# Per-head softmax division moved from the Pool engine into the Vector engine's attention-output read

A Trainium2 kernel in raw Bass, reviewed for correctness before it was run.

## The reference

~~~python
import numpy as np
import jax
import jax.numpy as jnp
def _softmax(x, axis=-1):
    return jax.nn.softmax(x, axis=axis)
def _gelu(x):
    return jax.nn.gelu(x, approximate=True)
def _silu(x):
    return jax.nn.silu(x)
def _sigmoid(x):
    return jax.nn.sigmoid(x)
def _layernorm(x, axis=-1, eps=1e-05):
    m = jnp.mean(x, axis=axis, keepdims=True)
    v = jnp.var(x, axis=axis, keepdims=True)
    return (x - m) / jnp.sqrt(v + eps)
def _scatter_add(tgt, idx, src, axis=0):
    return tgt.at[idx].add(src)
def _segment_sum(src, seg, n):
    return jax.ops.segment_sum(src, seg, n)
kernel_name = 'mk_cond_seq_d2_seqx_r2_1871d7'
def setup_inputs(seed: int=0):
    np.random.seed(seed)
    _w = jnp.asarray
    def _rec_inputs():
        import jax
        import jax.numpy as jnp
        _rk = jax.random.key(seed)
        x = 1.648e-05 + 1 * jax.random.normal(jax.random.fold_in(_rk, 1), (8, 512, 576), jnp.float32)
        _lenS = 512 - jax.random.randint(jax.random.fold_in(_rk, 7), (8,), 0, max(1, 512 // 4) + 1, jnp.int32)
        _lenS2 = 512 - jax.random.randint(jax.random.fold_in(_rk, 8), (8,), 0, max(1, 512 // 4) + 1, jnp.int32)
        cond_1152 = 0.00914911 + 1.00357 * jax.random.normal(jax.random.fold_in(_rk, 11), (8, 576), jnp.float32)
        return (x, cond_1152)
    x, cond_1152 = _rec_inputs()
    def _L0_cond_setup():
        import jax, jax.numpy as jnp
        import numpy as np
        B, L, C = (8, 512, 576)
        H = 16
        D = C // H
        FF = int(C * 4.0)
        EPS = 1e-06
        def _layernorm(x):
            mu = jnp.mean(x, axis=-1, keepdims=True)
            var = jnp.mean(jnp.square(x - mu), axis=-1, keepdims=True)
            return (x - mu) * jax.lax.rsqrt(var + EPS)
        def _modulate(x, shift, scale):
            return x * (1.0 + scale) + shift
        def _attention(h, W_qkv, b_qkv, W_proj, b_proj):
            b, l, c = h.shape
            qkv = h @ W_qkv + b_qkv
            qkv = qkv.reshape(b, l, 3, H, D)
            q, k, v = (qkv[:, :, 0], qkv[:, :, 1], qkv[:, :, 2])
            scale = D ** (-0.5)
            scores = jnp.einsum('blhd,bmhd->bhlm', q * scale, k)
            attn = jax.nn.softmax(scores, axis=-1)
            o = jnp.einsum('bhlm,bmhd->blhd', attn, v).reshape(b, l, c)
            return o @ W_proj + b_proj
        key = jax.random.key(seed)
        ks = jax.random.split(key, 12)
        s = 0.02
        return {'x': jax.random.normal(ks[0], (B, L, C), jnp.float32), 'c': jax.random.normal(ks[1], (B, 1, C), jnp.float32), 'W_qkv': jax.random.normal(ks[2], (C, 3 * C), jnp.float32) * s, 'b_qkv': jnp.zeros((3 * C,), jnp.float32), 'W_proj': jax.random.normal(ks[3], (C, C), jnp.float32) * s, 'b_proj': jnp.zeros((C,), jnp.float32), 'W_fc1': jax.random.normal(ks[4], (C, FF), jnp.float32) * s, 'b_fc1': jnp.zeros((FF,), jnp.float32), 'W_fc2': jax.random.normal(ks[5], (FF, C), jnp.float32) * s, 'b_fc2': jnp.zeros((C,), jnp.float32), 'W_ada': jax.random.normal(ks[6], (C, 6 * C), jnp.float32) * s, 'b_ada': jnp.zeros((6 * C,), jnp.float32)}
    _L0_cond_all = _L0_cond_setup()
    _L0_cond_in = {k: v for k, v in _L0_cond_all.items() if k in ('W_qkv', 'b_qkv', 'W_proj', 'b_proj', 'W_fc1', 'b_fc1', 'W_fc2', 'b_fc2', 'W_ada', 'b_ada')}
    del _L0_cond_all
    def _L1_cond_setup():
        import jax, jax.numpy as jnp
        import numpy as np
        from jax.scipy.linalg import expm
        N, D, COND_DIM = (576, 64, 576)
        B, T = (16, 512)
        def _rotation(cond, W, b):
            v = jax.nn.silu(cond) @ W.T + b
            iu, ju = jnp.triu_indices(D, k=1)
            A = jnp.zeros((cond.shape[0], D, D), dtype=v.dtype)
            A = A.at[:, iu, ju].set(v).at[:, ju, iu].set(-v)
            return expm(A)
        key = jax.random.key(seed)
        k1, k2, k3, k4, k5 = jax.random.split(key, 5)
        x = jax.random.normal(k1, (B, T, N), dtype=jnp.float32)
        cond = jax.random.normal(k2, (B, COND_DIM), dtype=jnp.float32)
        P = jax.random.normal(k3, (N, D), dtype=jnp.float32)
        n_skew = D * (D - 1) // 2
        bound = 1.0 / np.sqrt(COND_DIM)
        W = jax.random.uniform(k4, (n_skew, COND_DIM), minval=-bound, maxval=bound, dtype=jnp.float32)
        b = jax.random.uniform(k5, (n_skew,), minval=-bound, maxval=bound, dtype=jnp.float32)
        return {'x': x, 'cond': cond, 'P': P, 'W': W, 'b': b}
    _L1_cond_all = _L1_cond_setup()
    _L1_cond_in = {k: v for k, v in _L1_cond_all.items() if k in ('P', 'W', 'b')}
    del _L1_cond_all
    return {'x': x, 'cond_1152': cond_1152, 'L0_cond_W_qkv': _L0_cond_in['W_qkv'], 'L0_cond_b_qkv': _L0_cond_in['b_qkv'], 'L0_cond_W_proj': _L0_cond_in['W_proj'], 'L0_cond_b_proj': _L0_cond_in['b_proj'], 'L0_cond_W_fc1': _L0_cond_in['W_fc1'], 'L0_cond_b_fc1': _L0_cond_in['b_fc1'], 'L0_cond_W_fc2': _L0_cond_in['W_fc2'], 'L0_cond_b_fc2': _L0_cond_in['b_fc2'], 'L0_cond_W_ada': _L0_cond_in['W_ada'], 'L0_cond_b_ada': _L0_cond_in['b_ada'], 'L1_cond_P': _L1_cond_in['P'], 'L1_cond_W': _L1_cond_in['W'], 'L1_cond_b': _L1_cond_in['b']}
def reference(x, cond_1152, L0_cond_W_qkv, L0_cond_b_qkv, L0_cond_W_proj, L0_cond_b_proj, L0_cond_W_fc1, L0_cond_b_fc1, L0_cond_W_fc2, L0_cond_b_fc2, L0_cond_W_ada, L0_cond_b_ada, L1_cond_P, L1_cond_W, L1_cond_b):
    import jax
    import jax.numpy as jnp
    def _L0_cond_ref(x, c, W_qkv, b_qkv, W_proj, b_proj, W_fc1, b_fc1, W_fc2, b_fc2, W_ada, b_ada):
        import jax, jax.numpy as jnp
        import numpy as np
        B, L, C = (8, 512, 576)
        H = 16
        D = C // H
        FF = int(C * 4.0)
        EPS = 1e-06
        def _layernorm(x):
            mu = jnp.mean(x, axis=-1, keepdims=True)
            var = jnp.mean(jnp.square(x - mu), axis=-1, keepdims=True)
            return (x - mu) * jax.lax.rsqrt(var + EPS)
        def _modulate(x, shift, scale):
            return x * (1.0 + scale) + shift
        def _attention(h, W_qkv, b_qkv, W_proj, b_proj):
            b, l, c = h.shape
            qkv = h @ W_qkv + b_qkv
            qkv = qkv.reshape(b, l, 3, H, D)
            q, k, v = (qkv[:, :, 0], qkv[:, :, 1], qkv[:, :, 2])
            scale = D ** (-0.5)
            scores = jnp.einsum('blhd,bmhd->bhlm', q * scale, k)
            attn = jax.nn.softmax(scores, axis=-1)
            o = jnp.einsum('bhlm,bmhd->blhd', attn, v).reshape(b, l, c)
            return o @ W_proj + b_proj
        ada = jax.nn.silu(c) @ W_ada + b_ada
        shift_msa, scale_msa, gate_msa, shift_mlp, scale_mlp, gate_mlp = jnp.split(ada, 6, axis=-1)
        h = _modulate(_layernorm(x), shift_msa, scale_msa)
        x = x + gate_msa * _attention(h, W_qkv, b_qkv, W_proj, b_proj)
        h = _modulate(_layernorm(x), shift_mlp, scale_mlp)
        mlp = jax.nn.gelu(h @ W_fc1 + b_fc1, approximate=True) @ W_fc2 + b_fc2
        x = x + gate_mlp * mlp
        return x
    def _L1_cond_ref(x, cond, P, W, b):
        import jax, jax.numpy as jnp
        import numpy as np
        from jax.scipy.linalg import expm
        N, D, COND_DIM = (576, 64, 576)
        B, T = (16, 512)
        def _rotation(cond, W, b):
            v = jax.nn.silu(cond) @ W.T + b
            iu, ju = jnp.triu_indices(D, k=1)
            A = jnp.zeros((cond.shape[0], D, D), dtype=v.dtype)
            A = A.at[:, iu, ju].set(v).at[:, ju, iu].set(-v)
            return expm(A)
        U, _ = jnp.linalg.qr(P)
        R = _rotation(cond, W, b)
        z = jnp.einsum('btn,nd->btd', x, U)
        z_rot = jnp.einsum('btd,bde->bte', z, R)
        x_rot = x + jnp.einsum('btd,nd->btn', z_rot - z, U)
        return x_rot
    x = _L0_cond_ref(x, cond_1152[:, None, :], L0_cond_W_qkv, L0_cond_b_qkv, L0_cond_W_proj, L0_cond_b_proj, L0_cond_W_fc1, L0_cond_b_fc1, L0_cond_W_fc2, L0_cond_b_fc2, L0_cond_W_ada, L0_cond_b_ada)
    x = _L1_cond_ref(x, cond_1152, L1_cond_P, L1_cond_W, L1_cond_b)
    return x
_drawn_inputs = setup_inputs
def setup_inputs(seed=0):
    import zlib
    import numpy as np
    out = dict(_drawn_inputs(seed))
    spreads = {'L0_cond_b_qkv': (0.0, 0.594),
     'L0_cond_b_proj': (0.0, 0.1),
     'L0_cond_b_fc1': (0.0, 0.44),
     'L0_cond_b_fc2': (0.0, 0.273),
     'L0_cond_b_ada': (0.0, 0.1)}
    factors = {}
    for name, (base, spread) in spreads.items():
        noise = np.random.default_rng([zlib.crc32(name.encode()), seed]).standard_normal(out[name].shape)
        drawn = base * np.exp(spread * noise) if base else spread * noise
        out[name] = jnp.asarray(drawn.astype(out[name].dtype))
    for name, factor in factors.items():
        out[name] = (out[name] * factor).astype(out[name].dtype)
    return out
~~~

## The kernel before

This version passed the check below.

Parts that the change does not touch are left out, as marked.

~~~python
import concourse.bass as bass
import numpy as np
from concourse import mybir
from contextlib import ExitStack
BATCH, TOKENS, C = 8, 512, 576
HEADS = 16
HD = C // HEADS
FF = 4 * C
RANK = 64
PAR = 128
KT = 4
REM = C - KT * PAR
HALF = C // 2
TT = TOKENS // PAR
LN_EPS = 1e-6
SCALE = float(HD) ** -0.5
SQUARINGS = 16
TAYLOR = [1.0]
for _n in range(1, 13):
    TAYLOR.append(TAYLOR[-1] / _n)
W_PARTS, A_PARTS = 2 * KT + 1, 2 * KT + 2
PASSES = []
# ... lines 23 to 25 left out
QK_COLS = 2 * C
QK_TILES = QK_COLS // PAR
RING = 4
STACK = 3 * HD
MROW = STACK
# ... lines 31 to 39 left out
MOVES = {(s, p): 0 for s in range(RING) for p in range(2)}
MOVES_AFTER = []
# ... lines 42 to 47 left out
SLOTS = TT * HEADS
EARLY_QK = 3
FIRST_SLOT = [(0, ("v", 1, 0)), (2, ("v", 1, 1)), (4, ("qk", 3)), (6, ("v", 1, 2)), (7, ("tr", 0)), (9, ("p", 0, 0)),
# ... lines 51 to 55 left out
IN_ONE_SLOT = [("v", 1, 2), ("v", 1, 3), ("p", 0, 1), ("p", 1, 0), ("p", 2, 0), ("p", 2, 1)]
TR_SLOT = [_n for _n, _u in FIRST_SLOT if _u[0] == "tr"]
assert all(_n % TT == TT - 1 for _n in TR_SLOT)
MAX_LEAD = 10
STAT_SLOT, INVERT_SLOT, NORM_SLOT = 36, 39, 40
LOAD_SLOT, RESIDUAL_SLOT = 32, 48
EARLY = 5
EARLY_SLOT = 28
ACT_LAG, DVE_LAG = 1, 1
ELIM_SLOT = {TT * _h: _h for _h in range(HEADS)}
def shift(unit):
# ... lines 67 to 69 left out
    return 1 if early else 0
def is_there(b, n):
    return not isinstance(b, int) or 0 <= b * SLOTS + n < BATCH * SLOTS
PARTS_AT = {n: [] for n in range(SLOTS)}
ENDS_AT = {n: [] for n in range(-2, SLOTS)}
# ... lines 75 to 83 left out
G_ALL = _uses
# ... lines 85 to 90 left out
G_SHIFT = G_TABLE[1, FIRST_SLOT[0][1]] - G_ALL
assert G_ALL % 2 == 0 and G_SHIFT % 2 == 0
for _it in range(0, BATCH):
    for _n, _u in FIRST_SLOT:
        if (_it, _u) in G_TABLE and (_it > 0 or shift(_u) > 0):
            assert G_TABLE[_it, _u] == _it * G_ALL + G_SHIFT + POS[_u]
def g_use(it, unit):
    return G_TABLE[it, unit] if isinstance(it, int) else it * G_ALL + (G_SHIFT + POS[unit])
def g_bank(it, unit):
    return (G_TABLE[it, unit] if isinstance(it, int) else POS[unit]) % 2
def build(nc, x, cond_t, w_ada, b_ada, w_qk, b_qk, w_v, b_v, w_proj, b_proj, w_fc1, b_fc1, w_fc2,
          b_fc2, p_cols, p_rows, w_rot, ada_d, x1_d, rot_d, e_d, out):
    fp32, fp32r = mybir.dt.float32, mybir.dt.float32r
    ALU, ACT, AX = mybir.AluOpType, mybir.ActivationFunctionType, mybir.AxisListType
    ADD_ALL = bass.bass_isa.ReduceOp.add
    every = ExitStack()
    def sem(name):
        return every.enter_context(nc.semaphore(name))
    def sb(ctx, name, shape, dt=fp32):
        return ctx.enter_context(nc.sbuf_tensor(name, shape, dt))
# ... lines 111 to 114 left out
    with every:
        PB = [every.enter_context(nc.psum_tensor(f"bank{i}", [PAR, 512], fp32)) for i in range(8)]
# ... lines 117 to 161 left out
        ADA_CHUNKS = [(i, min(512, 6 * C - i)) for i in range(0, 6 * C, 512)]
        SPLITS = [(w_qk, wqk, QK_COLS), (w_v, wv, C), (w_proj, wp, C)]
        STAGES = [(src, dst, n, t) for src, dst, n in SPLITS for t in range(KT + 1)]
        PROJ = 2 * (KT + 1)
        xb = x.rearrange("b (t p) c -> b p t c", p=PAR)
        def load_x(engine, b):
            engine.dma_start(xln[:, :, :].unsqueeze(1), xb[bass.ds(b, 1)].rearrange("o p t c -> p o t c")).then_inc(x_in, 16)
        def statistics(dve, b, tt):
            if tt == 0:
# ... lines 171 to 321 left out
        hT = sb(acts, "hT", [PAR, A_PARTS, TOKENS], fp32r)
        vv = sb(acts, "vv", [PAR, TT, HEADS, 2 * HD + 1], fp32r)
        qkhi = [sb(acts, f"qkhi{i}", [PAR, TOKENS], fp32r) for i in range(2)]
        qklo = [sb(acts, f"qklo{i}", [PAR, TOKENS], fp32r) for i in range(2)]
# ... lines 326 to 331 left out
        plo = [sb(acts, f"plo{i}", [PAR, TOKENS], fp32r) for i in range(2)]
        ots = [sb(acts, f"ots{i}", [2 * HD + 1, TOKENS]) for i in range(2)]
        recip = [sb(acts, f"recip{i}", [PAR, TT]) for i in range(2)]
        oraw = [sb(acts, f"oraw{i}", [PAR, TT, HD]) for i in range(2)]
        early = sb(acts, "early", [PAR, TT, EARLY * HD])
        oo = sb(acts, "oo", [PAR, TT, C])
        aT = sb(acts, "aT", [PAR, A_PARTS, PAR], fp32r)
        gate = sb(acts, "gate", [PAR, C])
# ... lines 340 to 346 left out
        G, M, S, O = PB[0:2], PB[2:4], PB[4:6], PB[6]
        OW = 2 * HD + 2
        X, XM, XA = PB[7][:, 0:TT * OW], PB[7][0:TT, 0:PAR], PB[7][:, :].rearrange("p (f t) -> p f t", t=PAR)
        CONSTANTS = RING + 3
        modulated, hT_hi = sem("modulated"), sem("hT_hi")
        g_full, g_free = sem("g_full"), sem("g_free")
        v_hi = sem("v_hi")
        qk_hi = sem("qk_hi")
# ... lines 355 to 357 left out
        s_full, exp_f, exp_hi, p_lo, pv = sem("s_full"), sem("exp_f"), sem("exp_hi"), sem("p_lo"), sem("pv")
        ot_done, oT, recip_done, o_read, o_norm = sem("ot_done"), sem("oT"), sem("recip_done"), sem("o_read"), sem("o_norm")
        early_moved = sem("early_moved")
        ax_full, ax_free = sem("ax_full"), sem("ax_free")
        a_hi = sem("a_hi")
# ... lines 363 to 376 left out
        def has_next(b):
            return not isinstance(b, int) or 0 <= b < BATCH - 1
        def units(b, named):
            return [u for u in named if not isinstance(b, int) or (b, u) in G_TABLE]
        def v_use(b, half, tt):
            return g_use(b - shift(("v", half, tt)), ("v", half, tt))
        with nc.Block() as block:
            @block.sync
            def _(sp):
                for key in MOVES:
                    sp.sem_inc(moved[key], 16)
                sp.wait_ge(fixed, CONSTANTS)
                def slot(b, n):
                    for _, t in [u for u in units(b, ENDS_AT[n]) if u[0] == "qk"]:
                        bt = b + shift(("qk", t))
                        sp.wait_ge(g_free, g_use(b, ("qk", t)) + 3)
                        seen = set()
                        for h, is_k, r, rows, p0 in pieces(t):
                            if h not in seen:
                                if is_there(bt, TT * (h - RING)):
                                    sp.wait_ge(s_full, bt * SLOTS + TT * (h - RING + 1))
                                seen.add(h)
                            hi, lo = qkhi[t % 2][p0:p0 + rows, :], qklo[t % 2][p0:p0 + rows, :]
                            dst = (ks if is_k else qs)[h % RING]
                            for j, part in enumerate((hi, hi, lo) if is_k else (hi, lo, hi)):
                                sp.dma_start(f32(dst[j * HD + r:j * HD + r + rows, :]), f32(part)).then_inc(moved[h % RING, t % 2], 16)
                run(sp, slot)
            @block.gpsimd
            def _(pool):
                pool.memset(minus1[:, :], -1.0).then_inc(fixed, 1)
                pool.sem_inc(xo_done, 2)
                pool.sem_inc(o_norm, 2)
                pool.sem_inc(elim, 1)
                pool.wait_ge(fixed, CONSTANTS)
                CHOLESKY_OPS, LU_OPS, TURN_OPS = 10, 15, 2
                def cholesky_step(k):
                    base = k * CHOLESKY_OPS
                    pool.wait_ge(elim, base + 1)
                    alone(pool)
                    pool.tensor_copy(onehot[:, :], ident[0:RANK, bass.ds(k, 1)]).then_inc(elim, 1)
                    pool.tensor_copy(neg[:, :], below[:, bass.ds(k, 1)]).then_inc(elim, 1)
                    pool.tensor_copy(column[:, :], chol[:, bass.ds(k, 1)]).then_inc(elim, 1)
                    base = base + 3
                    pool.wait_ge(elim, base + 1)
                    alone(pool)
                    pool.tensor_scalar(masked[:, :], chol[:, :], onehot[:, :], None, ALU.mult).then_inc(elim, 1)
                    pool.wait_ge(elim, base + 2)
                    alone(pool)
                    pool.partition_all_reduce(prow[:, :], masked[:, :], RANK, ADD_ALL).then_inc(elim, 1)
                    pool.tensor_tensor(dcol[:, :], dcol[:, :], masked[:, bass.ds(k, 1)], ALU.add).then_inc(elim, 1)
                    pool.wait_ge(elim, base + 4)
                    alone(pool)
                    pool.tensor_tensor(inv[:, :], prow[:, bass.ds(k, 1)], minus1[:, :], ALU.pow).then_inc(elim, 1)
                    pool.wait_ge(elim, base + 5)
                    alone(pool)
                    pool.tensor_scalar(factor[:, :], column[:, :], inv[:, :], neg[:, :], ALU.mult, ALU.mult).then_inc(elim, 1)
# ... lines 433 to 471 left out
                    pool.wait_ge(elim, base + 6)
                    pool.tensor_tensor(inv[:, :], inv[:, :], minus1[:, :], ALU.pow).then_inc(elim, 1)
                    pool.tensor_tensor(placed[:, :], onehot[:, :], sign[:, :], ALU.mult).then_inc(elim, 1)
                    pool.wait_ge(elim, base + 8)
                    pool.tensor_tensor(scol[:, :], scol[:, :], placed[:, :], ALU.add).then_inc(elim, 1)
                    pool.tensor_scalar(factor[:, :], column[:, :], inv[:, :], neg[:, :], ALU.mult, ALU.mult).then_inc(elim, 1)
                    pool.wait_ge(elim, base + 10)
                    alone(pool)
                    pool.tensor_scalar(rows, prow[:, 0:RANK], factor[:, :], None, ALU.mult).then_inc(elim, 1)
                    pool.wait_ge(elim, base + 11)
                    pool.tensor_tensor(lu[:, :], lu[:, :], rows, ALU.add).then_inc(elim, 1)
                def load_next_x(b):
                    if not isinstance(b, int) or b >= 2:
                        pool.wait_ge(x1_out, 16 * TT * (b - 1))
                    load_x(pool, b)
                def load_residual(b):
                    if not isinstance(b, int) or b < BATCH - 1:
                        pool.wait_ge(g_full, g_use(b, ("ln", KT)) + 1)
                    if isinstance(b, int) and b == BATCH - 1:
                        pool.wait_ge(x1_out, 16 * TT * b)
                    pool.dma_start(xln[:, :, :].unsqueeze(1), xb[bass.ds(b, 1)].rearrange("o p t c -> p o t c")).then_inc(r_in, 16)
                    if not isinstance(b, int) or b >= 1:
                        pool.wait_ge(g_free, g_use(b, ("p", TT - 1, 1)) + 3)
                    pool.dma_start(gate[:, :], ada_d[bass.ds(b, 1), 2 * C:3 * C].partition_broadcast(PAR)).then_inc(gate_in, 16)
                def divide(b, n):
                    h = (n // TT - 1) % HEADS
                    pool.wait_ge(o_read, b * HEADS + n // TT + 1)
                    if h < EARLY:
                        if h == 0 and (not isinstance(b, int) or b >= 1):
                            pool.wait_ge(early_moved, b)
                        head = early[:, :, h * HD:(h + 1) * HD]
                    else:
                        if h == EARLY and (not isinstance(b, int) or b >= 1):
                            pool.wait_ge(g_full, g_use(b, ("tr", TT - 1)) + 1)
                        head = oo[:, :, h * HD:(h + 1) * HD]
                    pool.tensor_tensor(head, oraw[h % 2][:, :, :], recip[h % 2][:, :].unsqueeze(2).to_broadcast([PAR, TT, HD]), ALU.mult).then_inc(o_norm, 1)
                def add_x(b, it, qt):
                    pool.wait_ge(r_in, 16 * (b + 1))
                    pool.wait_ge(g_free, g_use(it, ("p", qt, 1)) + 3)
                    pool.tensor_tensor(xln[:, qt, :], xln[:, qt, :], xo[qt % 2][:, :], ALU.add).then_inc(xo_done, 1)
                    pool.wait_ge(xo_done, b * TT + qt + 3)
                    pool.dma_start(x1b[bass.ds(b, 1), :, qt, :].rearrange("o p c -> p o c"), xln[:, qt, :].unsqueeze(1)).then_inc(x1_out, 16)
                def slot(b, n, phase):
                    if n % TT == 3 and is_there(b, n - TT):
                        divide(b, n)
                    for _, qt, half in [u for u in units(b, ENDS_AT.get(n - 2, [])) if u[0] == "p"]:
                        if half == 1:
                            add_x(b - 1, b, qt)
                    if n == LOAD_SLOT and has_next(b):
                        load_next_x(b + 1)
                    if n == INVERT_SLOT and has_next(b):
                        invert(pool, b + 1)
                    if n == RESIDUAL_SLOT and is_there(b, 0):
                        load_residual(b)
                    if n in ELIM_SLOT and is_there(b, 0):
                        (sign_step if phase else cholesky_step)((b - phase * (BATCH // 2)) * HEADS + ELIM_SLOT[n])
                for b in (-1, 0):
                    for n in range(SLOTS):
                        slot(b, n, 0)
                with pool.Fori(1, BATCH // 2) as b:
                    for n in range(SLOTS):
                        slot(b, n, 0)
                turn_to_signs()
                with pool.Fori(BATCH // 2, BATCH - 1) as b:
                    for n in range(SLOTS):
                        slot(b, n, 1)
                for b in (BATCH - 1, BATCH):
                    for n in range(SLOTS):
                        slot(b, n, 1)
                pool.wait_ge(x1_out, 16 * TT * BATCH)
            @block.scalar
            def _(act):
                act.sem_inc(ot_done, 1)
                act.sem_inc(mrow_done, 1)
                def hT_his(it, f):
                    act.wait_ge(modulated, (it + 1) * (KT + 1) + f + 1)
# ... lines 548 to 553 left out
                def v_his(it, half, tt):
                    u = ("v", half, tt)
                    act.wait_ge(g_full, g_use(it, u) + 1)
                    act.activation(vv[:, tt, 8 * half:8 * half + 8, 0:HD], G[g_bank(it, u)][:, 0:HALF].rearrange("p (h d) -> p h d", d=HD), ACT.Copy).then_inc(v_hi, 1)
                def qk_his(it, t):
                    u = ("qk", t)
                    b = it + shift(u)
                    act.wait_ge(g_full, g_use(it, u) + 1)
                    for (ring, parity), total in MOVES.items():
                        if parity == t % 2 and total:
# ... lines 564 to 566 left out
                def a_his(it, qt):
                    u = ("tr", qt)
                    g = g_bank(it, u)
                    act.wait_ge(ax_full, (it - 1) * TT + qt + 1)
                    act.activation(aT[:, 0:KT, :], XA, ACT.Copy).then_inc(a_hi, 1)
                    act.wait_ge(g_full, g_use(it, u) + 1)
                    act.activation(aT[0:REM, 2 * KT, :], G[g][0:REM, 0:PAR], ACT.Copy).then_inc(a_hi, 1)
                    act.activation(aT[REM:PAR, 2 * KT, :], G[g][0:REM, 0:PAR], ACT.Copy).then_inc(a_hi, 1)
                def probabilities(b, n):
                    act.wait_ge(s_full, b * SLOTS + n + 1)
                    if is_there(b, n - 2):
                        act.wait_ge(pv, b * SLOTS + n - 1)
                    act.activation(phi[n % 2][:, :], S[n % 2][:, :], ACT.Exp, scale=SCALE).then_inc(exp_hi, 1)
                    if is_there(b, n - 2):
                        act.wait_ge(p_lo, b * SLOTS + n - 1)
                    act.activation(pf[n % 2][:, :], S[n % 2][:, :], ACT.Exp, scale=SCALE).then_inc(exp_f, 1)
                def take_o(b, n):
                    ho = b * HEADS + n // TT - 1
                    act.wait_ge(pv, b * SLOTS + n)
                    act.wait_ge(oT, ho + 1)
                    act.activation(ots[(n // TT - 1) % 2][:, :], O[0:2 * HD + 1, :], ACT.Copy).then_inc(ot_done, 1)
                def copy_mrow(b, h):
                    act.wait_ge(mT, b * HEADS + h + 1)
                    if is_there(b, TT * (h - 2)):
                        act.wait_ge(mrow_in[h % 2], b * (8 * HEADS) + 16 * (h // 2))
                    act.activation(mrow[h % 2][:, :], XM, ACT.Copy).then_inc(mrow_done, 1)
                def move_mrow(b, h):
                    act.wait_ge(mrow_done, b * HEADS + h + 2)
                    act.dma_start(f32(qs[h % RING][MROW:MROW + 1, :]), f32(mrow[h % 2][:, :])).then_inc(mrow_in[h % 2], 16)
                def move_early(b):
                    act.wait_ge(o_norm, b * HEADS + EARLY + 2)
                    if not isinstance(b, int) or b >= 1:
                        act.wait_ge(g_full, g_use(b, ("tr", TT - 1)) + 1)
                    act.activation(oo[:, :, 0:EARLY * HD], early[:, :, :], ACT.Copy).then_inc(early_moved, 1)
                def slot(b, n):
                    if is_there(b, n):
                        probabilities(b, n)
                    if n % TT == 0 and is_there(b, n - 1):
                        take_o(b, n)
                    if (n + 5) % TT == 0 and is_there(b, n + 5):
                        copy_mrow(b, (n + 5) // TT)
                    if (n + 4) % TT == 0 and is_there(b, n + 4):
                        move_mrow(b, (n + 4) // TT)
                    if n == EARLY_SLOT and is_there(b, 0):
                        move_early(b)
                    for u in units(b, ENDS_AT.get(n - ACT_LAG - 1, [])):
                        if u[0] == "ln":
                            hT_his(b, u[1])
                    for u in units(b, ENDS_AT.get(n - ACT_LAG, [])):
                        if u[0] == "v":
                            v_his(b, u[1], u[2])
                        if u[0] == "qk":
                            qk_his(b, u[1])
                        if u[0] == "tr":
                            a_his(b, u[1])
                run(act, slot)
            @block.vector
            def _(dve):
                for i in range(RING):
                    dve.memset(f32(ks[i][:, :]), 1.0).then_inc(fixed, 1)
                dve.memset(f32(vv[:, :, :, :]), 1.0).then_inc(fixed, 1)
                dve.memset(f32(ones33[:, :]), 1.0).then_inc(fixed, 1)
                dve.sem_inc(g_free, 2)
                dve.sem_inc(m_read, 2)
                dve.sem_inc(o_read, 1)
                def modulate(it, f):
                    rows = PAR if f < KT else REM
                    bank = G[g_bank(it, ("ln", f))][0:rows, :]
                    dve.wait_ge(g_full, g_use(it, ("ln", f)) + 1)
                    dve.tensor_scalar(bank, bank, adaT[0:rows, 1, f, bass.ds(it + 1, 1)], adaT[0:rows, 0, f, bass.ds(it + 1, 1)],
                                      ALU.mult, ALU.add).then_inc(modulated, 1)
                def hT_los(it, f):
                    rows = PAR if f < KT else REM
                    dve.wait_ge(hT_hi, (KT + 2) * (it + 1) + (f + 1 if f < KT else KT + 2))
                    part = hT[0:rows, KT + f if f < KT else A_PARTS - 1, :]
                    hi = hT[0:rows, f if f < KT else 2 * KT, :]
                    dve.tensor_tensor(part, G[g_bank(it, ("ln", f))][0:rows, :], f32(hi), ALU.subtract).then_inc(g_free, 1)
                def v_los(it, half, tt):
                    u = ("v", half, tt)
                    dve.wait_ge(v_hi, (it + shift(u)) * (2 * TT) + TT * half + tt + 1)
                    heads = vv[:, tt, 8 * half:8 * half + 8, :]
                    dve.tensor_tensor(heads[:, :, HD + 1:2 * HD + 1], G[g_bank(it, u)][:, 0:HALF].rearrange("p (h d) -> p h d", d=HD),
                                      f32(heads[:, :, 0:HD]), ALU.subtract).then_inc(g_free, 1)
                def qk_los(it, t):
                    u = ("qk", t)
                    dve.wait_ge(qk_hi, (it + shift(u)) * QK_TILES + t + 1)
                    dve.scalar_tensor_tensor(qklo[t % 2][:, :], G[g_bank(it, u)][:, :], bqk[:, t:t + 1], f32(qkhi[t % 2][:, :]),
                                             ALU.add, ALU.subtract).then_inc(g_free, 1)
                def a_los(it, qt):
                    g = g_bank(it, ("tr", qt))
                    dve.wait_ge(a_hi, 3 * ((it - 1) * TT + qt) + 1)
                    dve.tensor_tensor(aT[:, KT:2 * KT, :], XA, f32(aT[:, 0:KT, :]), ALU.subtract).then_inc(ax_free, 1)
                    dve.wait_ge(a_hi, 3 * ((it - 1) * TT + qt) + 3)
                    dve.tensor_tensor(aT[0:REM, A_PARTS - 1, :], G[g][0:REM, 0:PAR], f32(aT[0:REM, 2 * KT, :]),
                                      ALU.subtract).then_inc(g_free, 1)
                def gated(it, qt, half):
                    u = ("p", qt, half)
                    if half == 0:
                        dve.wait_ge(gate_in, 16 * it)
                        dve.wait_ge(xo_done, (it - 1) * TT + qt + 1)
                    cols = slice(half * HALF, (half + 1) * HALF)
                    dve.wait_ge(g_full, g_use(it, u) + 1)
                    dve.tensor_tensor(xo[qt % 2][:, cols], G[g_bank(it, u)][:, 0:HALF], gate[:, cols], ALU.mult).then_inc(g_free, 1)
                def row_max(b, m):
                    dve.wait_ge(m_full, b * SLOTS + m + 1)
                    if m % TT == 0 and is_there(b, m - 2 * TT):
                        dve.wait_ge(mT, b * HEADS + m // TT - 1)
                    dve.tensor_reduce(negm[m // TT % 2][:, m % TT:m % TT + 1], M[m % 2][:, :], AX.X, ALU.max, negate=True).then_inc(m_read, 1)
                def p_los(b, n):
                    dve.wait_ge(exp_f, b * SLOTS + n + 1)
                    dve.wait_ge(exp_hi, b * SLOTS + n + 1)
                    if is_there(b, n - 2):
                        dve.wait_ge(pv, b * SLOTS + n - 1)
                    dve.tensor_tensor(plo[n % 2][:, :], pf[n % 2][:, :], f32(phi[n % 2][:, :]), ALU.subtract).then_inc(p_lo, 1)
                def read_o(b, n):
                    ho, i = b * HEADS + n // TT - 1, (n // TT - 1) % 2
                    view = X.rearrange("p (t c) -> p t c", c=OW)
                    dve.wait_ge(oT, ho + 3)
                    dve.wait_ge(o_norm, ho + 1)
                    dve.reciprocal(recip[i][:, :], view[:, :, HD]).then_inc(recip_done, 1)
                    pair = view[:, :, 0:2 * (HD + 1)].rearrange("p t (two d) -> p t d two", two=2)[:, :, 0:HD, :]
                    dve.wait_ge(recip_done, ho + 1)
                    dve.tensor_reduce(oraw[i][:, :, :], pair, AX.X, ALU.add).then_inc(o_read, 1)
                def slot(b, n):
                    if is_there(b, n + MAX_LEAD - 1):
                        row_max(b, n + MAX_LEAD - 1)
                    if is_there(b, n):
                        p_los(b, n)
                    if n % TT == 2 and is_there(b, n - TT):
                        read_o(b, n)
                    for u in units(b, ENDS_AT.get(n - DVE_LAG, [])):
                        if u[0] == "ln":
                            modulate(b, u[1])
                        if u[0] == "v":
                            v_los(b, u[1], u[2])
                        if u[0] == "qk":
                            qk_los(b, u[1])
                        if u[0] == "tr":
                            a_los(b, u[1])
                        if u[0] == "p":
                            gated(b, u[1], u[2])
                    for u in units(b, ENDS_AT.get(n - DVE_LAG - 1, [])):
                        if u[0] == "ln":
                            hT_los(b, u[1])
                    if STAT_SLOT <= n < STAT_SLOT + TT and has_next(b):
                        statistics(dve, b + 1, n - STAT_SLOT)
                    if NORM_SLOT <= n < NORM_SLOT + TT // 2 and has_next(b):
                        normalise(dve, b + 1, 2 * (n - NORM_SLOT))
# ... lines 715 to 717 left out
            def _(pe):
                pe.sem_inc(oT, 2)
                pe.wait_ge(fixed, CONSTANTS)
                def halves(part, passes):
# ... lines 722 to 724 left out
                def transpose_x(it, f):
                    rows = PAR if f < KT else REM
                    u = ("ln", f)
                    pe.wait_ge(g_free, g_use(it, u) + 1)
                    alone(pe)
                    for tt in range(TT):
                        if f == 0:
                            pe.wait_ge(ln_norm, (it + 1) * TT + tt + 1)
                        mm = pe.transpose(G[g_bank(it, u)][0:rows, tt * PAR:(tt + 1) * PAR], xln[:, tt, f * PAR:f * PAR + rows], ident[:, :])
                    mm.then_inc(g_full, 1)
                def v_tile(it, half, tt, part):
                    u = ("v", half, tt)
                    if part == 0:
                        pe.wait_ge(g_free, g_use(it, u) + 1)
                    for (w, a, rows), first, last in halves(part, PASSES):
                        mm = pe.matmul(G[g_bank(it, u)][:, 0:HALF], hT[0:rows, a, tt * PAR:(tt + 1) * PAR],
                                       wv[0:rows, w, half * HALF:(half + 1) * HALF], start=first, stop=last)
                    if part == 1:
                        mm.then_inc(g_full, 1)
                def qk_tile(it, t, part):
                    u = ("qk", t)
                    if part == 0:
                        if t == 0:
                            pe.wait_ge(g_free, g_use(it, ("ln", KT)) + 3)
                        pe.wait_ge(g_free, g_use(it, u) + 1)
                    for (w, a, rows), first, last in halves(part, PASSES):
                        mm = pe.matmul(G[g_bank(it, u)][:, :], wqk[0:rows, w, t * PAR:(t + 1) * PAR], hT[0:rows, a, :],
                                       start=first, stop=last)
                    if part == 1:
                        mm.then_inc(g_full, 1)
                def transpose_out(it, qt):
                    u = ("tr", qt)
                    g = g_bank(it, u)
                    if qt == 0:
                        pe.wait_ge(o_norm, it * HEADS + 2)
                        pe.wait_ge(early_moved, it)
                    pe.wait_ge(o_read, it * HEADS + (TR_SLOT[qt] // TT + 1 if is_there(it, 0) else 1))
                    if is_there(it, TR_SLOT[qt] + 5):
                        pe.wait_ge(mrow_done, it * HEADS + (TR_SLOT[qt] + 5) // TT + 2)
                    for f in range(KT):
                        mm = pe.transpose(XA[:, f, :], oo[:, qt, f * PAR:(f + 1) * PAR], ident[:, :])
                    mm.then_inc(ax_full, 1)
                    pe.wait_ge(g_free, g_use(it, u) + 1)
                    alone(pe)
                    pe.transpose(G[g][0:REM, 0:PAR], oo[:, qt, KT * PAR:C], ident[:, :]).then_inc(g_full, 1)
                def project(it, qt, half, part):
                    u = ("p", qt, half)
                    cols = slice(half * HALF, (half + 1) * HALF)
                    bank = G[g_bank(it, u)][:, 0:HALF]
                    if part == 0:
                        pe.wait_ge(g_free, g_use(it, u) + 1)
                        if half == 0:
                            pe.wait_ge(ax_free, (it - 1) * TT + qt + 1)
                            pe.wait_ge(g_free, g_use(it, ("tr", qt)) + 3)
                        pe.matmul(bank, ones33[:, :], bias2[:, cols], start=True, stop=False)
                    for (w, a, rows), _, last in halves(part, PASSES):
                        mm = pe.matmul(bank, aT[0:rows, a, :], wp[0:rows, w, cols], start=False, stop=last)
                    if part == 1:
                        mm.then_inc(g_full, 1)
                def scores_for_max(b, m):
                    h, bm = m // TT % HEADS, b + m // SLOTS
                    if m % TT == 0:
                        for (ring, parity), total in MOVES.items():
# ... lines 788 to 794 left out
                def transpose_max(b, h):
                    pe.wait_ge(m_read, b * SLOTS + TT * (h + 1) + 2)
                    pe.wait_ge(mrow_done, b * HEADS + h + 1)
                    if is_there(b, TT * (h - 3)):
                        pe.wait_ge(o_read, b * HEADS + h - 1)
                    pe.transpose(XM, negm[h % 2][:, :], ident[:, :]).then_inc(mT, 1)
                def scores(b, m):
                    h, kt = m // TT % HEADS, m % TT
                    if kt == 0:
                        pe.wait_ge(mrow_in[h % 2], b * (8 * HEADS) + 16 * (m // TT // 2 + 1))
                    if is_there(b, m - 2):
                        pe.wait_ge(exp_f, b * SLOTS + m - 1)
                    pe.matmul(S[m % 2][:, :], ks[h % RING][:, kt * PAR:(kt + 1) * PAR], qs[h % RING][:, :],
                              start=True, stop=True).then_inc(s_full, 1)
                def values(b, n):
                    h, kt = n // TT, n % TT
                    if kt == 0:
                        pe.wait_ge(ot_done, b * HEADS + h + 1)
                    if h % 8 == 0:
                        pe.wait_ge(g_free, v_use(b, h // 8, kt) + 3)
                    pe.wait_ge(p_lo, b * SLOTS + n + 1)
                    v = vv[:, kt, h, 0:2 * HD + 1]
                    pe.matmul(O[0:2 * HD + 1, :], v, phi[n % 2][:, :], start=(kt == 0), stop=False)
                    pe.matmul(O[0:2 * HD + 1, :], v, plo[n % 2][:, :], start=False, stop=(kt == TT - 1)).then_inc(pv, 1)
                def transpose_o(b, n):
                    ho, i = b * HEADS + n // TT - 1, (n // TT - 1) % 2
                    pe.wait_ge(ot_done, ho + 2)
                    pe.wait_ge(o_read, ho + 1)
                    if is_there(b, n + 3):
                        pe.wait_ge(mrow_done, b * HEADS + (n + 3) // TT + 2)
                    for _, qt in [u for u in units(b, ENDS_AT[n - 2] if n > 1 else []) if u[0] == "tr"]:
                        pe.wait_ge(ax_free, (b - 1) * TT + qt + 1)
# ... lines 827 to 857 left out
        FT = FF // PAR
# ... lines 859 to 861 left out
        UT = sb(every, "UT", [RANK, C])
        CH = 2 * PAR
        CT, NC = CH // PAR, TOKENS // CH
        CHUNKS = BATCH * NC
# ... lines 866 to 892 left out
        VC = 256
        NV = RANK * RANK // VC
        VR = 4
        vrow = [sb(rot, f"vrow{i}", [BATCH, VC]) for i in range(VR)]
        NS = 3
        FIRST_CHUNKS = 10
        wst = [sb(rot, f"wst{i}", [PAR, C]) for i in range(NS)]
        SQ = [RANK, BATCH, RANK]
# ... lines 901 to 903 left out
        NR = 9 * BATCH * RANK // ((KT + 1) * VC)
# ... lines 905 to 925 left out
        WS = []
# ... lines 927 to 935 left out
        GROUPS = (range(0, BATCH // 2), range(BATCH // 2, BATCH))
# ... lines 937 to 1138 left out
        Y, F, G = PB[0:4], PB[4:6], PB[6:8]
        EXTRAS = {1: ("t", 0), 2: ("z", 0), 3: ("o", 0), 4: ("t", 1), 5: ("z", 1), 6: ("o", 1), 9: ("ln", 0), 13: ("ln", 1)}
        STATS_AT, NORM_AT = {6: 0, 11: 1}, {7: 0, 12: 1}
        K_POS = {("t", 0): 0, ("z", 0): 2, ("o", 0): 3, ("t", 1): 5, ("z", 1): 7, ("o", 1): 8, ("ln", 0): 10, ("ln", 1): 12}
        K_ALL, K_TAIL = 14, 10
# ... lines 1144 to 1169 left out
        with nc.Block() as block:
            @block.sync
            def _(sp):
# ... lines 1173 to 1178 left out
                def chunk(b, j):
# ... lines 1180 to 1183 left out
                    if j == 0 and chunk_exists(n):
# ... lines 1185 to 1191 left out
                        if chunk_exists(n - 1):
                            sp.wait_ge(k_full, k_use(n, ("z", 1)) + 1)
                            alone(sp)
                        sp.dma_start(ecur[:, 0:KT, :].unsqueeze(1), e_d[bass.ds(b, 1), :, 0:KT * RANK].rearrange("o p (f e) -> p o f e", e=RANK)).then_inc(e_in, 16)
                        sp.dma_start(ecur[0:REM, KT, :].unsqueeze(1), e_d[bass.ds(b, 1), 0:REM, KT * RANK:(KT + 1) * RANK].rearrange("o p e -> p o e")).then_inc(e_in, 16)
                    if chunk_exists(n - 1):
                        bp, jp = (b, j - 1) if j else (b - 1, NC - 1)
                        sp.wait_ge(out_done, 2 * CT * n)
                        sp.dma_start(outc[bass.ds(bp, 1), :, jp * CT:(jp + 1) * CT, :].rearrange("o p t c -> p o t c"), xs[:, :, :].unsqueeze(1)).then_inc(xs_out, 16)
                        sp.wait_ge(xs_out, 16 * n)
                        alone(sp)
                    if chunk_exists(n):
                        sp.dma_start(xs[:, :, :].unsqueeze(1), x1c[bass.ds(b, 1), :, j * CT:(j + 1) * CT, :].rearrange("o p t c -> p o t c")).then_inc(xs_in, 16)
                    if chunk_exists(n + 1):
                        sp.dma_start(load_xa(n + 1, 1), x1c[bass.ds(bn, 1), :, first + 1, :].rearrange("o p c -> p o c")).then_inc(xa_in, 16)
# ... lines 1207 to 1436 left out
def declare(nc, laid):
    f = mybir.dt.float32
    aps = {k: nc.dram_tensor(k, v.shape, mybir.dt.from_np(v.dtype), kind="ExternalInput").ap() for k, v in laid.items()}
    for name, shape in (("ada_d", (BATCH, 6 * C)), ("x1_d", (BATCH, TOKENS, C)), ("rot_d", (BATCH, RANK * RANK)),
                        ("e_d", (BATCH, PAR, (KT + 1) * RANK))):
        aps[name] = nc.dram_tensor(name, shape, f).ap()
    aps["out"] = nc.dram_tensor("out", (BATCH, TOKENS, C), f, kind="ExternalOutput").ap()
# ... lines 1444 to 1453 left out
~~~

## The change

After each head, the attention output is reduced and multiplied by the reciprocal of the softmax sum. The change runs that multiply on the Vector engine, straight after the reduction in `read_o`, instead of in a separate Pool step one slot later. Pool keeps its loads, the residual adds and the elimination steps, and `o_norm` is now counted by the Vector engine. This removes a cross-engine hand-off per head and the wait that guarded the reuse of `oraw` and `recip`.

~~~diff
--- before.py
+++ after.py
@@ -404,9 +404,8 @@
             @block.gpsimd
             def _(pool):
                 pool.memset(minus1[:, :], -1.0).then_inc(fixed, 1)
                 pool.sem_inc(xo_done, 2)
-                pool.sem_inc(o_norm, 2)
                 pool.sem_inc(elim, 1)
                 pool.wait_ge(fixed, CONSTANTS)
                 CHOLESKY_OPS, LU_OPS, TURN_OPS = 10, 15, 2
                 def cholesky_step(k):
@@ -492,29 +491,15 @@
                     pool.dma_start(xln[:, :, :].unsqueeze(1), xb[bass.ds(b, 1)].rearrange("o p t c -> p o t c")).then_inc(r_in, 16)
                     if not isinstance(b, int) or b >= 1:
                         pool.wait_ge(g_free, g_use(b, ("p", TT - 1, 1)) + 3)
                     pool.dma_start(gate[:, :], ada_d[bass.ds(b, 1), 2 * C:3 * C].partition_broadcast(PAR)).then_inc(gate_in, 16)
-                def divide(b, n):
-                    h = (n // TT - 1) % HEADS
-                    pool.wait_ge(o_read, b * HEADS + n // TT + 1)
-                    if h < EARLY:
-                        if h == 0 and (not isinstance(b, int) or b >= 1):
-                            pool.wait_ge(early_moved, b)
-                        head = early[:, :, h * HD:(h + 1) * HD]
-                    else:
-                        if h == EARLY and (not isinstance(b, int) or b >= 1):
-                            pool.wait_ge(g_full, g_use(b, ("tr", TT - 1)) + 1)
-                        head = oo[:, :, h * HD:(h + 1) * HD]
-                    pool.tensor_tensor(head, oraw[h % 2][:, :, :], recip[h % 2][:, :].unsqueeze(2).to_broadcast([PAR, TT, HD]), ALU.mult).then_inc(o_norm, 1)
                 def add_x(b, it, qt):
                     pool.wait_ge(r_in, 16 * (b + 1))
                     pool.wait_ge(g_free, g_use(it, ("p", qt, 1)) + 3)
                     pool.tensor_tensor(xln[:, qt, :], xln[:, qt, :], xo[qt % 2][:, :], ALU.add).then_inc(xo_done, 1)
                     pool.wait_ge(xo_done, b * TT + qt + 3)
                     pool.dma_start(x1b[bass.ds(b, 1), :, qt, :].rearrange("o p c -> p o c"), xln[:, qt, :].unsqueeze(1)).then_inc(x1_out, 16)
                 def slot(b, n, phase):
-                    if n % TT == 3 and is_there(b, n - TT):
-                        divide(b, n)
                     for _, qt, half in [u for u in units(b, ENDS_AT.get(n - 2, [])) if u[0] == "p"]:
                         if half == 1:
                             add_x(b - 1, b, qt)
                     if n == LOAD_SLOT and has_next(b):
@@ -628,8 +613,9 @@
                 dve.memset(f32(ones33[:, :]), 1.0).then_inc(fixed, 1)
                 dve.sem_inc(g_free, 2)
                 dve.sem_inc(m_read, 2)
                 dve.sem_inc(o_read, 1)
+                dve.sem_inc(o_norm, 2)
                 def modulate(it, f):
                     rows = PAR if f < KT else REM
                     bank = G[g_bank(it, ("ln", f))][0:rows, :]
                     dve.wait_ge(g_full, g_use(it, ("ln", f)) + 1)
@@ -681,13 +667,23 @@
                 def read_o(b, n):
                     ho, i = b * HEADS + n // TT - 1, (n // TT - 1) % 2
                     view = X.rearrange("p (t c) -> p t c", c=OW)
                     dve.wait_ge(oT, ho + 3)
-                    dve.wait_ge(o_norm, ho + 1)
                     dve.reciprocal(recip[i][:, :], view[:, :, HD]).then_inc(recip_done, 1)
                     pair = view[:, :, 0:2 * (HD + 1)].rearrange("p t (two d) -> p t d two", two=2)[:, :, 0:HD, :]
                     dve.wait_ge(recip_done, ho + 1)
                     dve.tensor_reduce(oraw[i][:, :, :], pair, AX.X, ALU.add).then_inc(o_read, 1)
+                    h = (n // TT - 1) % HEADS
+                    if h < EARLY:
+                        if h == 0 and (not isinstance(b, int) or b >= 1):
+                            dve.wait_ge(early_moved, b)
+                        head = early[:, :, h * HD:(h + 1) * HD]
+                    else:
+                        if h == EARLY and (not isinstance(b, int) or b >= 1):
+                            dve.wait_ge(g_full, g_use(b, ("tr", TT - 1)) + 1)
+                        head = oo[:, :, h * HD:(h + 1) * HD]
+                    dve.wait_ge(o_read, ho + 2)
+                    dve.tensor_tensor(head, oraw[i][:, :, :], recip[i][:, :].unsqueeze(2).to_broadcast([PAR, TT, HD]), ALU.mult).then_inc(o_norm, 1)
                 def slot(b, n):
                     if is_there(b, n + MAX_LEAD - 1):
                         row_max(b, n + MAX_LEAD - 1)
                     if is_there(b, n):
~~~

## The check

The check is the build for the chip, then a run in the instruction-level simulator with its race detector on. The run must end, and the outputs must be finite and agree with the reference within bounds. The ways it can end:

A. it passes
B. a data race: two accesses to the same memory (SBUF, PSUM or DRAM) that nothing orders, a PSUM bank conflict among them
C. a semaphore race: a wait that different increments can meet, or an increment or clear that is not ordered with a wait and can change what the wait sees
D. deadlock or hang: instructions wait on each other for ever, whether the build finds the cycle, the simulator stops, or the run times out
E. NaN or inf turns up in an output or on the way
F. wrong values: finite, but they differ from the reference by more than the check allows
G. a read of memory that was never written or still holds another tile's data, or an access out of bounds
H. the build refuses the kernel: no space, an operand or instruction that the hardware rules do not allow, or a check of the builder such as low-precision accumulation
I. the chip stops the program with an error

## The review, before the run

**Counts.** `read_o` runs for `n % TT == 2` with `is_there(b, n - TT)`. The old `divide` ran for `n % TT == 3` under the same test. Both give 128 heads, from b=0, n=6/7 to b=8, n=2/3. `o_norm` still starts at 2 and gains one per head. `transpose_out` waits `it * HEADS + 2` and `move_early` waits `b * HEADS + EARLY + 2`, and both keep their meaning. Safe.

**Read after write on the Vector engine.** `recip` is covered by `dve.wait_ge(recip_done, ho + 1)`. `oraw` is covered by `dve.wait_ge(o_read, ho + 2)`, since `o_read` starts at 1. Safe.

**`early` and `oo`.** Head 0 waits `early_moved >= b`, and head 5 waits for `g_full` of the last `tr` unit. ACT writes columns 0 to 5·HD of `oo`, and the Vector engine writes the rest. Safe.

**Deadlock.** The Vector engine now blocks at slot 26 on the last `tr`.
- `EARLY = 5` and `LOAD_SLOT = 32` point to slot 23 for that unit.
- It then needs `o_read` through head 4 (slot 22) and bank releases from earlier slots. `o_read` is incremented before the new wait.
- `early_moved` comes from slot 28 of the previous block. No cycle found.

**Operands.** Both SBUF inputs of the multiply start at partition 0, and the shapes are `[128, 4, 36]`. fp32 throughout, same arithmetic. Safe.

**Reuse of `oraw[i]` and `recip[i]`.** The removed `dve.wait_ge(o_norm, ho + 1)` ordered head ho−2's multiply before the overwrite. Reader and writer now share one in-order engine, with a whole head between them. This is probably accepted, though the code elsewhere waits explicitly even on its own engine's results.

**What Pool loses.** This place deserves the least trust. `divide` was also Pool's regular wait on the rest of the machine, through `pool.wait_ge(o_read, ...)`. Tracing Pool without it:
- Block −1: `has_next(-1)` is false, `is_there(-1, 0)` is false and there are no `p` units. Pool does nothing.
- Block 0, slots 0 to 31: there is no batch −1, so no `add_x` runs. Eight `cholesky_step` calls run, and the waits visible in them are on `elim`, which Pool raises itself.
- Block 0, slot 32: `load_next_x(1)`. Its guard is `if not isinstance(b, int) or b >= 2`, so with b=1 there is no wait. `load_x` starts a DMA over the whole of `xln`.

`xln` still holds normalised batch 0. PE reads it in this same `nc.Block` through `transpose_x(-1, f)`, the `ln` units of iteration −1. Those reads are announced by `g_full`, which Pool first waits on in `load_residual(0)` at slot 48, after this load.

Pool's one cross-engine wait before slot 32 is `pool.wait_ge(fixed, CONSTANTS)`. It covers only the initial memsets and says nothing about PE.

Before the change, `divide(0, 7)` to `divide(0, 31)` waited `o_read >= 2` up to 8. The Vector engine reaches those values only after waiting on `g_full` for the `ln` units in `modulate`, so the old load was ordered after the transposes by that chain. The diff deletes the chain and puts nothing in its place. Cholesky time may separate the two accesses in practice, but no semaphore does.

Later loads are safe. From batch 2 on, `load_next_x` waits `x1_out`, which follows `add_x`, then `r_in`, then `load_residual`'s `g_full` wait. `gate`, `xo` and the residual load keep their own waits.

The expected first failure is a write-after-read race on `xln`: Pool's DMA for batch 1 against PE's transposes of batch 0. A race on `oraw` or `recip` is a weaker second candidate of the same class.

Chances: A 12%, B 78%, C 2%, D 3%, E 1%, F 2%, G 1%, H 1%, I 0%.

Forecast: B

## The result

The version failed with a data race.

~~~text
RaceCondition: Single-core race (core 0)
WRITE(xln) without proper synchronization with prior op READ(xln) which is PE instruction #71, but this WRITE is only synchronized with PE instructions through #70. The current op is SDMA packets on SWDGE queue 0 (qPoolDynamic) engines 0,1,2,3,4,5,6,7,8,9,10,11,12,13,14,15 (#16 on engine 0).
Prior Instruction I-8240 :  PE Matmult wait:S[ln_norm]>=1 out=[dt.float32@bank0_set:[[512, 128], [1, 128]]] in=[dt.float32@ident_set:[[128, 128], [1, 128]], dt.float32@xln_set:[[2304, 128], [1, 128]]] start_tensor_calc=True stop_tensor_calc=True is_transpose=True tile_size=(128, 128) tile_position=(0, 0) 
Current Instruction I-1105 :  PL DMACopy out=[dt.float32@xln_set:[[2304, 128], [576, 4], [1, 576]]] in=[dt.float32@x_set+294912:[[576, 128], [73728, 4], [1, 576]]] queue=qPoolDynamic mode=Copy oob_is_err=True cce_op=AluOpType.bypass single_packet=False ant_dge_precooked=False  update:S[x_in]+=16
~~~

## The repair

A later version passed the same check. Against the failing version:

~~~diff
--- before.py
+++ after.py
@@ -476,18 +476,20 @@
                     pool.tensor_scalar(factor[:, :], column[:, :], inv[:, :], neg[:, :], ALU.mult, ALU.mult).then_inc(elim, 1)
                     pool.wait_ge(elim, base + 10)
                     alone(pool)
                     pool.tensor_scalar(rows, prow[:, 0:RANK], factor[:, :], None, ALU.mult).then_inc(elim, 1)
                     pool.wait_ge(elim, base + 11)
                     pool.tensor_tensor(lu[:, :], lu[:, :], rows, ALU.add).then_inc(elim, 1)
                 def load_next_x(b):
                     if not isinstance(b, int) or b >= 2:
                         pool.wait_ge(x1_out, 16 * TT * (b - 1))
+                    if isinstance(b, int) and b == 1:
+                        pool.wait_ge(g_full, g_use(-1, ("ln", KT)) + 1)
                     load_x(pool, b)
                 def load_residual(b):
                     if not isinstance(b, int) or b < BATCH - 1:
                         pool.wait_ge(g_full, g_use(b, ("ln", KT)) + 1)
                     if isinstance(b, int) and b == BATCH - 1:
                         pool.wait_ge(x1_out, 16 * TT * b)
                     pool.dma_start(xln[:, :, :].unsqueeze(1), xb[bass.ds(b, 1)].rearrange("o p t c -> p o t c")).then_inc(r_in, 16)
                     if not isinstance(b, int) or b >= 1:
                         pool.wait_ge(g_free, g_use(b, ("p", TT - 1, 1)) + 3)
~~~

## Why

**The fault.** The diff deletes `divide` from Pool, and with it `pool.wait_ge(o_read, b * HEADS + n // TT + 1)`. That line protected the division's own operands. It also kept Pool from running ahead of PE during the first real block, and nothing replaced it in that second role.

**Reading the message.**
- The current instruction is a Pool DMA into all of `xln` that raises `S[x_in]`, so it is `load_x` and not `load_residual`, which raises `r_in`.
- The source offset is 294912 = 512 · 576, one whole batch, so it loads batch 1. This is `load_next_x(1)`, called at `LOAD_SLOT` = 32 of block b=0.
- The prior instruction is a PE transpose that waits `S[ln_norm]>=1`. `transpose_x` waits `(it + 1) * TT + tt + 1`, which is 1 only for it=−1, tt=0. That wait is issued only for f=0, and the `xln` operand has no offset. It is the first transpose of `transpose_x(-1, 0)`, reading normalised batch 0.
- "only synchronized with PE instructions through #70" says that nothing Pool had waited on reached even this first read, #71.

**Pool's path to the load.** Block −1 gives Pool nothing to do, because `has_next(-1)` and `is_there(-1, 0)` are both false, and neither there nor in block 0 is there a finished batch for `add_x`. In block 0, slots 0 to 31, eight elimination steps run, at slots 0, 4, …, 28. Their visible waits are on `elim`, which Pool raises itself. At slot 32 the guard `if not isinstance(b, int) or b >= 2` is false for b=1, so the DMA starts with no wait.

**What ordered it before.** From `divide(0, 7)` to `divide(0, 31)`, Pool waited `o_read` ≥ 2 up to 8. The Vector engine raises `o_read` from 1 to 2 only in head 0's `read_o`. Earlier in its program `modulate(-1, f)` waits for `g_full` of each `ln` unit, and PE raises that after the unit's transposes. So PE's reads of `xln` preceded the load through PE, the Vector engine and Pool.

**The repair.** It adds one wait, for b=1 only: `pool.wait_ge(g_full, g_use(-1, ("ln", KT)) + 1)`. In `transpose_x` the `g_full` increment sits on the last transpose of a unit. PE completes matmuls in program order, so reaching this count means that all 5 · 4 = 20 transposes of iteration −1 have finished reading `xln`.

This cures the race, because the DMA now cannot be issued before the last of those reads. It is the same form as the wait already in `load_residual`. Later batches need no such line, since their `x1_out` wait follows `add_x`, then `r_in`, then `load_residual`'s `g_full` wait.

The repair is only these two lines. The division stays on the Vector engine, and `dve.wait_ge(o_norm, ho + 1)` is not restored. The later version passed, so neither the new place of the division nor the reuse of `oraw` and `recip` was what failed.

**Not settled.** The tool names one unordered pair. That the other 19 transposes were equally unordered follows from the bound #70 together with the code, in which PE issues them after that first one. What synchronised Pool with PE through #70 lies in lines left out. The report lists the READ as the prior op; it does not show whether the DMA would have landed before the later transposes read, or whether the values would have come out wrong.

## On a chip

It is a real hazard on a chip: the Trainium skill's "Trainium Architecture — The Big Picture" says that engines run in parallel and synchronise only through semaphores, so raw batch 1 could replace normalised batch 0 in `xln` before PE has read it, giving wrong values with no error. By the code, eight elimination steps on Pool precede the load and may leave PE time to finish. No chip run is shown, so whether the overlap would ever occur is open.

## The review in hindsight

The review was right, on the class and on the exact pair of accesses. The deciding step was to treat the deleted `pool.wait_ge(o_read, ...)` as an ordering for everything after it on Pool, then walk Pool from block −1 to slot 32. There it found "with b=1 there is no wait" and asked who still read `xln`. Comparing with `load_residual`, whose `g_full` wait comes only at slot 48, closed the argument.

Its second candidate, the reuse of `oraw[i]` and `recip[i]` after the removed `o_norm` wait, did not hold. The repaired version leaves that code as it was and passes. The review had already rated it as probably accepted, so this did not affect the forecast.

## What to carry to other kernels

When work moves from one engine to another, list every wait that leaves the old engine with it, and for each later DMA, read or write on that engine ask which of those waits ordered it. A wait written for one buffer can be the only thing ordering the reuse of another. Check the first trips separately: where a guard such as `b >= 2` skips a wait, ask whether the skipped trips have anything to be ordered after and, if so, what else orders them. Engines synchronise only through semaphores, so long work placed ahead of an access does not order it.
